# A change to a kernel

A Trainium2 kernel in Tile for eight cores. Each change is traced through the code before it is run; then its result is given, and at the end why.

## The inputs

From the reference program:

~~~python
kernel_name = 'mk_seq_postln_d1_jaxref_r8_28d2cb'
~~~

The reference program's inputs, by name, type and shape, before any split over the cores:

~~~text
L0_attn_x: bfloat16 [4, 1024, 128]
L0_attn_W_Q: bfloat16 [128, 128]
L0_attn_W_K: bfloat16 [128, 128]
L0_attn_W_V: bfloat16 [128, 128]
L0_attn_W_O: bfloat16 [128, 128]
L0_ffn_Wg: bfloat16 [128, 8]
L0_ffn_bg: bfloat16 [8]
L0_ffn_W1: bfloat16 [8, 128, 512]
L0_ffn_b1: bfloat16 [8, 512]
L0_ffn_W2: bfloat16 [8, 512, 128]
L0_ffn_b2: bfloat16 [8, 128]
~~~

## The kernel

This version passes the check below.

~~~python
import numpy as np
from contextlib import ExitStack
from concourse import bass, mybir
from concourse.masks import make_identity
BF = mybir.dt.bfloat16
F32 = mybir.dt.float32
A = mybir.AluOpType
F = mybir.ActivationFunctionType
AX = mybir.AxisListType
B, S, D, H, DK, E, HID = 4, 1024, 128, 16, 8, 8, 512
NQ = 512
SC = 1.0 / float(np.sqrt(8.0))
def input_shard_spec():
    return {"L0_attn_x": (("core_a", "core_b"), None, None)}
def _bf16(a):
    import ml_dtypes
    return np.ascontiguousarray(a.astype(np.float32)).astype(ml_dtypes.bfloat16)
def _tables():
    theta = 1.0 / 10000.0 ** (np.arange(0, DK, 2, dtype=np.float32) / DK)
    ang = np.arange(S, dtype=np.float32)[None, :] * theta.astype(np.float32)[:, None]
    cos, sin = np.cos(ang), np.sin(ang)
    cos8 = np.concatenate([cos, cos], 0)
    sin8 = np.concatenate([-sin, sin], 0)
    ktab = np.tile(np.concatenate([cos8, cos8, sin8, sin8], 0), (4, 1))
    qfull = np.tile(np.concatenate([cos8, sin8, cos8, sin8], 0), (4, 1))
    per = np.zeros((2, 128, NQ + 64), np.float32)
    rowid = np.zeros((2, 128, 4), np.float32)
    for p in range(2):
        q = np.arange(NQ)
        rows = 4 * (q // 2) + 2 * p + q % 2
        per[p, :, :256] = qfull[:, rows[:256]]
        per[p, :, 256:320] = rows[None, :64] >= np.arange(128)[:, None]
        per[p, :, 320:] = qfull[:, rows[256:]]
        rowid[p] = rows.reshape(4, 128).T
    return _bf16(ktab), _bf16(per), rowid
class K:
    pass
def kernel(tc, ins, outs):
    nc = tc.nc
    x = ins["L0_attn_x"]
    out = outs[0]
    ktab_np, per_np, rowid_np = _tables()
    ktab_d = nc.inline_tensor(ktab_np, name="ktab")
    per_d = nc.inline_tensor(per_np, name="pertab")
    rowid_d = nc.inline_tensor(rowid_np, name="rowidtab")
    st = ExitStack()
    with st:
        cp = st.enter_context(tc.sbuf_pool(name="const", bufs=1))
        wp = st.enter_context(tc.sbuf_pool(name="work", bufs=3))
        pa = st.enter_context(tc.psum_pool(name="pacc", bufs=2))
        att = ExitStack()
        pp = att.enter_context(tc.psum_pool(name="ps", bufs=3))
        cache = {}
        def acc_tile(shape, dt, name):
            return pa.tile(shape, dt, name=name, tag="acc")
        def ct(shape, dt, name):
            if name not in cache:
                cache[name] = cp.tile(shape, dt, name=name)
            return cache[name]
        par_pe = nc.tensor.partition_id() % 2
        wqk = cp.tile([128, 2, D], BF, name="wqk")
        xk = cp.tile([128, 8, D], BF, name="xk")
        xkv = x[0].rearrange("(t s) d -> s t d", s=128)
        nc.sync.dma_start(xk[:, 0:4, :], xkv[:, 0:4, :])
        nc.scalar.dma_start(wqk[:, 0, :], ins["L0_attn_W_Q"][:, :])
        nc.scalar.dma_start(wqk[:, 1, :], ins["L0_attn_W_K"][:, :])
        pid = nc.sync.partition_id()
        par = pid % 2
        ktab = cp.tile([128, S], BF, name="ktabs")
        per = cp.tile([128, NQ + 64], BF, name="per")
        nc.sync.dma_start(per[:, 0:320], per_d[bass.ds(par, 1), :, 0:320].rearrange("o a b -> (o a) b"))
        nc.scalar.dma_start(ktab[:, 0:512], ktab_d[:, 0:512])
        wv = cp.tile([128, D], BF, name="wv")
        nc.sync.dma_start(wv[:], ins["L0_attn_W_V"][:, :])
        nc.sync.dma_start(xk[:, 4:8, :], xkv[:, 4:8, :])
        nc.sync.dma_start(ktab[:, 512:1024], ktab_d[:, 512:1024])
        nc.sync.dma_start(per[:, 320:576], per_d[bass.ds(par, 1), :, 320:576].rearrange("o a b -> (o a) b"))
        wo = cp.tile([128, D], BF, name="wo")
        nc.sync.dma_start(wo[:], ins["L0_attn_W_O"][:, :])
        xq = cp.tile([128, 2, 2, D], BF, name="xq")
        xv = x[0].rearrange("(h k p m) d -> p k h (m d)", h=2, p=2, m=2)
        nc.sync.dma_start(xq[:].rearrange("k h m d -> k h (m d)"), xv[bass.ds(par, 1)].rearrange("o k h f -> (o k) h f"))
        rowid = cp.tile([128, 4], F32, name="rowid")
        nc.sync.dma_start(rowid[:], rowid_d[bass.ds(par, 1)].rearrange("o a b -> (o a) b"))
        wg = cp.tile([128, E], BF, name="wg")
        nc.sync.dma_start(wg[:], ins["L0_ffn_Wg"][:, :])
        wgr0 = cp.tile([128, E], BF, name="wgr0")
        nc.sync.dma_start(wgr0[:], ins["L0_ffn_Wg"][0:1, :].rearrange("a b -> (a b)").partition_broadcast(128))
        b2 = cp.tile([E, D], BF, name="b2")
        nc.sync.dma_start(b2[:], ins["L0_ffn_b2"][:, :])
        w1 = cp.tile([128, E, HID], BF, name="w1")
        nc.sync.dma_start(w1[:], ins["L0_ffn_W1"][:, :, :].rearrange("e f h -> f e h"))
        w1r0 = cp.tile([128, E, HID], BF, name="w1r0")
        nc.sync.dma_start(w1r0[:], ins["L0_ffn_W1"][:, 0, :].partition_broadcast(128))
        w2 = cp.tile([128, E, 4, D], BF, name="w2")
        nc.sync.dma_start(w2[:], ins["L0_ffn_W2"][:, :, :].rearrange("e (c h) f -> h e c f", h=128))
        ident = cp.tile([128, 128], BF, name="ident")
        make_identity(nc, ident[:])
        va = cp.tile([128, 8, H, 9], BF, name="va")
        nc.gpsimd.memset(va[:, :, :, 8], 1.0)
        odd_bufs = []
        for g in range(4):
            ob = cp.tile([128, 2, 4, 128], BF, name=f"odd{g}")
            nc.gpsimd.memset(ob[:, :, :, 0:64], 0.0)
            odd_bufs.append(ob)
        onec = cp.tile([128, 1], BF, name="onec")
        nc.gpsimd.memset(onec[:], 1.0)
        mhalf = cp.tile([128, 2], F32, name="mhalf")
        nc.gpsimd.memset(mhalf[:], -0.5)
        iot = cp.tile([128, 2, E], F32, name="iot")
        nc.gpsimd.iota(iot[:], pattern=[[0, 2], [1, E]], base=0, channel_multiplier=0, allow_small_or_imprecise_dtypes=True)
        mask = per[:, 256:320]
        x1h, x1l = [], []
        for part in range(2):
            th = cp.tile([128, 2, 128], BF, name=f"x1h{part}")
            nc.gpsimd.memset(th[:, :, 0:1], 1.0)
            tl = cp.tile([128, 2, 128], BF, name=f"x1l{part}")
            nc.gpsimd.memset(tl[:, :, 0:1], 0.0)
            x1h.append(th)
            x1l.append(tl)
        wgd = cp.tile([128, E], F32, name="wgd")
        wgh = cp.tile([128, E], BF, name="wgh")
        wgl = cp.tile([128, E], BF, name="wgl")
        nc.gpsimd.tensor_tensor(wgd[:], wg[:], wgr0[:], op=A.subtract)
        nc.gpsimd.tensor_copy(wgh[:], wgd[:])
        nc.gpsimd.tensor_tensor(wgl[:], wgd[:], wgh[:], op=A.subtract)
        nc.gpsimd.dma_start(wgh[0:1], ins["L0_ffn_bg"][:][None, :])
        pq = cp.tile([128, H, 2, 2, 8], BF, name="pq")
        pk = cp.tile([128, H, 2, 2, 8], BF, name="pk")
        idv = ident[:].rearrange("d (h e) -> d h e", e=8)
        wqp0 = cp.tile([128, 2, 128], BF, name="wqp0")
        wqpr = cp.tile([128, 2, 384], BF, name="wqpr")
        xT = cp.tile([128, S], BF, name="xT")
        wvT = cp.tile([128, 128], BF, name="wvT")
        woT = cp.tile([128, 128], BF, name="woT")
        q2 = cp.tile([128, 4, NQ], BF, name="q2")
        k2 = cp.tile([128, 4, S], BF, name="k2")
        xTq = xT[:].rearrange("d (k p m) -> d k p m", p=2, m=2)
        def build_perm(a, b):
            for r in range(2):
                nc.vector.tensor_copy(pq[:, a:b, r, 0, :], idv[:, a:b])
                nc.vector.tensor_copy(pq[:, a:b, r, 1, 0:4], idv[:, a:b, 4:8])
                nc.vector.tensor_copy(pq[:, a:b, r, 1, 4:8], idv[:, a:b, 0:4])
            for r in range(2):
                nc.vector.tensor_copy(pk[:, a:b, 0, r, :], idv[:, a:b])
                nc.vector.tensor_copy(pk[:, a:b, 1, r, 0:4], idv[:, a:b, 4:8])
                nc.vector.tensor_copy(pk[:, a:b, 1, r, 4:8], idv[:, a:b, 0:4])
        def pad_weights(ps, a, b, dst):
            for i, pm in enumerate((pq, pk)):
                nc.tensor.matmul(ps, lhsT=wqk[:, i, :], rhs=pm[:, a:b].rearrange("d h a b e -> d (h a b e)"), start=True, stop=True) if False else \
                    nc.tensor.matmul(ps[:, i, 0:32 * (b - a)], lhsT=wqk[:, i, :], rhs=pm[:, a:b].rearrange("d h a b e -> d (h a b e)"), start=True, stop=True)
            nc.scalar.copy(dst[:], ps[:, :, 0:32 * (b - a)])
        def xtrans(h):
            ps = acc_tile([128, 4, 128], BF, "xT_ps")
            for t in range(4):
                nc.tensor.transpose(ps[:, t, :], xk[:, 4 * h + t, :], ident[:])
            nc.vector.tensor_copy(xT[:, h * 512:(h + 1) * 512], ps[:].rearrange("d t s -> d (t s)"))
        def wtrans(dst, src, copy):
            ps = acc_tile([128, 128], BF, "wt_ps")
            nc.tensor.transpose(ps[:], src[:], ident[:])
            copy(dst[:], ps[:])
        def wpad(i, g):
            return wqp0[:, i, :] if g == 0 else wqpr[:, i, (g - 1) * 128:g * 128]
        def project(g, h):
            ps = pp.tile([128, 2, 512], F32, name="pj", tag="sc")
            nc.tensor.matmul(ps[:, 0, 0:256].rearrange("p (k o m) -> p k o m", o=1, m=2), lhsT=wpad(0, g),
                             rhs=xTq[:, 128 * h:128 * h + 128, bass.ds(par_pe, 1), :],
                             start=True, stop=True)
            nc.tensor.matmul(ps[:, 1, :], lhsT=wpad(1, g), rhs=xT[:, h * 512:(h + 1) * 512], start=True, stop=True)
            nc.vector.tensor_tensor(q2[:, g, h * 256:(h + 1) * 256], ps[:, 0, 0:256], per[:, h * 320:h * 320 + 256], op=A.mult)
            nc.vector.tensor_tensor(k2[:, g, h * 512:(h + 1) * 512], ps[:, 1, :], ktab[:, h * 512:(h + 1) * 512], op=A.mult)
        def vproj(h, copy):
            ps = acc_tile([128, 4, 128], F32, "pv")
            for t in range(4):
                tt = 4 * h + t
                nc.tensor.matmul(ps[:, t, :], lhsT=xT[:, tt * 128:(tt + 1) * 128], rhs=wvT[:], start=True, stop=True)
            copy(va[:, 4 * h:4 * h + 4, :, 0:8], ps[:].rearrange("s t (h e) -> s t h e", e=8))
        o = cp.tile([128, 4, 128], BF, name="o")
        rz = cp.tile([128, 2, 2, H], F32, name="rz")
        class Acc:
            def __init__(self, part):
                self.t = None
                self.part = part
            def pv(self, lhsT, t, c, h):
                first = self.t is None
                if first:
                    self.t = acc_tile([128, 2, H, 9], F32, f"acc{self.part}")
                nc.tensor.matmul(self.t[:, c, h, :], lhsT=lhsT, rhs=va[:, t, h, :],
                                 start=first, stop=True, skip_group_check=True)
            def normalize(self):
                part = self.part
                nc.vector.reciprocal(rz[:, part], self.t[:, :, :, 8])
                nc.vector.tensor_tensor(o[:, 2 * part:2 * part + 2, :].rearrange("p c (j e) -> p c j e", e=8),
                                        self.t[:, :, :, 0:8],
                                        rz[:, part].unsqueeze(3).broadcast_to([128, 2, H, 8]), op=A.mult)
        def unit(acc, g, jp, pieces, masked):
            base = 2 * acc.part
            sc = pp.tile([128, 2, 512], F32, name="sc", tag="sc")
            for (t, co, qo, n) in pieces:
                for jj in range(2):
                    j = 2 * jp + jj
                    nc.tensor.matmul(sc[:, jj, co:co + n],
                                     lhsT=k2[32 * j:32 * j + 32, g, t * 128:(t + 1) * 128],
                                     rhs=q2[32 * j:32 * j + 32, g, qo:qo + n],
                                     start=True, stop=True)
            pt = wp.tile([128, 2, 512], BF, name="pt", bufs=6)
            nc.scalar.activation(pt[:], sc[:], F.Exp, scale=SC)
            def msk():
                v = pt[:].rearrange("p j (a b) -> p j a b", b=128)[:, :, 0:4:3, 0:64]
                mv = mask.rearrange("p (a b c) -> p a b c", a=1, b=1).broadcast_to([128, 2, 2, 64])
                nc.vector.tensor_tensor(v, v, mv, op=A.mult)
            def fin():
                for (t, co, qo, n) in pieces:
                    for c in range(n // 128):
                        for jj in range(2):
                            acc.pv(pt[:, jj, co + c * 128:co + c * 128 + 128], t, qo // 128 + c - base, 4 * g + 2 * jp + jj)
            return (msk if masked else None), fin
        def odd_unit(acc, gp, jp):
            part = acc.part
            sc = pp.tile([128, 2, 512], F32, name="sco", tag="sc")
            for gg in range(2):
                for i in range(2):
                    t = 4 * part + 2 * i + 1
                    for jj in range(2):
                        j = 2 * jp + jj
                        nc.tensor.matmul(sc[:, jj, gg * 128 + 64 * i:gg * 128 + 64 * i + 64],
                                         lhsT=k2[32 * j:32 * j + 32, 2 * gp + gg, t * 128:(t + 1) * 128],
                                         rhs=q2[32 * j:32 * j + 32, 2 * gp + gg, 64 * t:64 * t + 64],
                                         start=True, stop=True)
            pt = odd_bufs[2 * gp + jp]
            v = pt[:, :, :, 64:128]
            nc.scalar.activation(v, sc[:, :, 0:256].rearrange("p j (i c) -> p j i c", i=4), F.Exp, scale=SC)
            def msk():
                mv = mask.rearrange("p (a b c) -> p a b c", a=1, b=1).broadcast_to([128, 2, 4, 64])
                nc.vector.tensor_tensor(v, v, mv, op=A.mult)
            def fin():
                for gg in range(2):
                    for i in range(2):
                        for jj in range(2):
                            acc.pv(pt[:, jj, 2 * gg + i, :], 4 * part + 2 * i + 1, i, 4 * (2 * gp + gg) + 2 * jp + jj)
            return msk, fin
        UA = [(0, 0, 0, 256), (1, 256, 128, 128), (2, 384, 128, 128)]
        UB = [[(0, 0, 256, 256), (1, 256, 256, 256)],
              [(2, 0, 256, 256), (3, 256, 256, 256)],
              [(4, 0, 256, 256), (5, 256, 384, 128), (6, 384, 384, 128)]]
        masks, pvs_ = [], []
        def step(mf=None):
            if mf is not None:
                masks.append(mf[0])
                pvs_.append(mf[1])
        def drain(nm, npv):
            while len(masks) > nm:
                f = masks.pop(0)
                if f is not None:
                    f()
            while len(pvs_) > npv:
                pvs_.pop(0)()
        accA, accB = Acc(0), Acc(1)
        ET = mybir.EngineType
        st.enter_context(tc.manual_schedule(engines={ET.PE, ET.DVE, ET.Activation}))
        build_perm(0, 4)
        build_perm(4, 16)
        xtrans(0)
        pad_weights(acc_tile([128, 2, 128], F32, "wps0"), 0, 4, wqp0)
        project(0, 0)
        pad_weights(pp.tile([128, 2, 512], F32, name="wps", tag="sc"), 4, 16, wqpr)
        wtrans(wvT, wv, nc.scalar.copy)
        vproj(0, nc.scalar.copy)
        U = lambda g, jp: step(unit(accA, g, jp, UA, True))
        O = lambda gp, jp: step(odd_unit(accA, gp, jp))
        U(0, 0)
        project(1, 0)
        U(0, 1)
        drain(1, 2)
        U(1, 0)
        project(2, 0)
        drain(1, 2)
        U(1, 1)
        drain(1, 2)
        O(0, 0)
        project(3, 0)
        drain(1, 2)
        O(0, 1)
        drain(1, 2)
        U(2, 0)
        xtrans(1)
        drain(1, 2)
        U(2, 1)
        drain(1, 2)
        U(3, 0)
        project(0, 1)
        drain(1, 2)
        U(3, 1)
        vproj(1, nc.vector.tensor_copy)
        drain(1, 2)
        O(1, 0)
        drain(1, 2)
        O(1, 1)
        drain(1, 2)
        def prep_w1():
            nc.gpsimd.tensor_tensor(w1[:], w1[:], w1r0[:], op=A.subtract)
            nc.gpsimd.dma_start(w1[0:1], ins["L0_ffn_b1"][:, :][None, :, :])
        prep_w1()
        T = [K(), K()]
        def lnstats(src, nm):
            stt = ct([128, 2, 6], F32, f"st{nm}")
            mv = ct([128, 2, 2], F32, f"mv{nm}")
            rs = ct([128, 2], F32, f"rs{nm}")
            for m in range(2):
                nc.vector.bn_stats(stt[:, m, :], src[:, m, :])
            for m in range(2):
                nc.vector.bn_aggr(mv[:, m, :], stt[:, m, :])
            nc.vector.tensor_scalar(rs[:], mv[:, :, 1], 1e-5, None, op0=A.add)
            nc.gpsimd.tensor_tensor(rs[:], rs[:], mhalf[:], op=A.pow)
            return mv, rs
        def post(part):
            k = T[part]
            n = str(part)
            oT_ps = acc_tile([128, 2, 128], BF, "oT_ps")
            for c in range(2):
                nc.tensor.transpose(oT_ps[:, c, :], o[:, 2 * part + c, :], ident[:])
            oT = ct([128, 256], BF, "oT" + n)
            nc.vector.tensor_copy(oT[:], oT_ps[:].rearrange("p c q -> p (c q)"))
            yield
            oTv = oT[:].rearrange("e (k m) -> e m k", m=2)
            y_ps = acc_tile([128, 2, 128], F32, "y_ps")
            for m in range(2):
                nc.tensor.matmul(y_ps[:, m, :], lhsT=oTv[:, m, :], rhs=woT[:], start=True, stop=True)
            xr = ct([128, 2, 128], F32, "xr" + n)
            nc.vector.tensor_tensor(xr[:], y_ps[:], xq[:, part], op=A.add)
            mv, rs = lnstats(xr, "a" + n)
            yield
            xh, xl = x1h[part], x1l[part]
            for m in range(2):
                nc.vector.tensor_scalar(xh[:, m, 1:128], xr[:, m, 1:128], mv[:, m, 0:1], rs[:, m:m + 1], op0=A.subtract, op1=A.mult)
            xT_ps = acc_tile([128, 2, 2, 128], BF, "xlT_ps")
            for m in range(2):
                nc.tensor.transpose(xT_ps[:, 0, m, :], xh[:, m, :], ident[:])
            k.x1 = ct([128, 2, 128], F32, "x1" + n)
            for m in range(2):
                nc.vector.tensor_scalar(k.x1[:, m, :], xr[:, m, :], mv[:, m, 0:1], rs[:, m:m + 1], op0=A.subtract, op1=A.mult)
            nc.vector.tensor_tensor(xl[:, :, 1:128], k.x1[:, :, 1:128], xh[:, :, 1:128], op=A.subtract)
            yield
            for m in range(2):
                nc.tensor.transpose(xT_ps[:, 1, m, :], xl[:, m, :], ident[:])
            k.xf = ct([128, 2, 2, 128], BF, "xf" + n)
            nc.vector.tensor_copy(k.xf[:], xT_ps[:])
            yield
            lg_ps = acc_tile([128, 2, E], F32, "lg_ps")
            for m in range(2):
                nc.tensor.matmul(lg_ps[:, m, :], lhsT=k.xf[:, 0, m, :], rhs=wgh[:], start=True, stop=False)
                nc.tensor.matmul(lg_ps[:, m, :], lhsT=k.xf[:, 0, m, :], rhs=wgl[:], start=False, stop=False)
                nc.tensor.matmul(lg_ps[:, m, :], lhsT=k.xf[:, 1, m, :], rhs=wgh[:], start=False, stop=True)
            lg = ct([128, 2, E], F32, "lg" + n)
            nc.vector.tensor_copy(lg[:], lg_ps[:])
            mx = ct([128, 2, 8], F32, "mx" + n)
            ix = ct([128, 2, 8], mybir.dt.uint32, "ix" + n)
            for m in range(2):
                nc.vector.max(mx[:, m, :], lg[:, m, :])
            ex = ct([128, 2, E], F32, "exl" + n)
            th = ct([128, 2, E], F32, "th" + n)
            nc.vector.tensor_tensor(ex[:], lg[:], mx[:, :, 0:1].broadcast_to([128, 2, E]), op=A.subtract)
            nc.scalar.activation(th[:], ex[:], F.Tanh, scale=0.5)
            for m in range(2):
                nc.vector.max_index(ix[:, m, :], mx[:, m, :], lg[:, m, :])
            ixf = ct([128, 2, 2], F32, "ixf" + n)
            nc.vector.tensor_copy(ixf[:], ix[:, :, 0:2])
            yield
            m0 = ct([128, 2, E], F32, "m0" + n)
            m1 = ct([128, 2, E], F32, "m1" + n)
            nc.vector.tensor_tensor(m0[:], iot[:], ixf[:, :, 0:1].broadcast_to([128, 2, E]), op=A.is_equal)
            nc.vector.tensor_tensor(m1[:], iot[:], ixf[:, :, 1:2].broadcast_to([128, 2, E]), op=A.is_equal)
            nc.vector.tensor_tensor(m0[:], m0[:], m1[:], op=A.add)
            nc.vector.tensor_scalar(ex[:], th[:], -1.0, 1.0, op0=A.mult, op1=A.add)
            nc.vector.reciprocal(ex[:], ex[:])
            nc.vector.scalar_tensor_tensor(ex[:], th[:], 1.0, ex[:], op0=A.add, op1=A.mult)
            nc.vector.tensor_tensor(m0[:], m0[:], ex[:], op=A.mult)
            sm = ct([128, 2, 2], F32, "sm" + n)
            nc.vector.tensor_reduce(sm[:, 0, :], ex[:], op=A.add, axis=AX.X)
            nc.vector.tensor_reduce(sm[:, 1, :], m0[:], op=A.add, axis=AX.X)
            den = ct([128, 2], F32, "den" + n)
            nc.vector.scalar_tensor_tensor(den[:], sm[:, 0, :], 1e-8, sm[:, 1, :], op0=A.mult, op1=A.add)
            nc.vector.reciprocal(den[:], den[:])
            k.sel = ct([128, 2, E], F32, "sel" + n)
            nc.vector.tensor_tensor(k.sel[:], m0[:], den[:].unsqueeze(2).broadcast_to([128, 2, E]), op=A.mult)
            selb = ct([128, 2, E], BF, "selb" + n)
            nc.vector.tensor_copy(selb[:], k.sel[:])
            yield
            sT_ps = acc_tile([E, 2, 128], BF, "sT_ps")
            for m in range(2):
                nc.tensor.transpose(sT_ps[:, m, :], selb[:, m, :], ident[:])
            sT = ct([E, 2, 128], BF, "sT" + n)
            nc.vector.tensor_copy(sT[:], sT_ps[:])
            yield
            bb_ps = acc_tile([128, 2, 128], F32, "bb_ps")
            for m in range(2):
                nc.tensor.matmul(bb_ps[:, m, :], lhsT=sT[:, m, :], rhs=b2[:], start=True, stop=True)
            k.ac = ct([128, 2, 128], F32, "ac" + n)
            nc.vector.tensor_tensor(k.ac[:], bb_ps[:], k.x1[:], op=A.add)
        def run(gen, n=99):
            for _ in range(n):
                if next(gen, StopIteration) is StopIteration:
                    break
        post0 = post(0)
        nu = 0
        for g in range(4):
            for jp in range(2):
                for ui, u in enumerate(UB):
                    if nu >= 4:
                        run(post0, 1)
                    step(unit(accB, g, jp, u, ui == 2))
                    nu += 1
                    drain(1, 2)
                    if nu == 2:
                        accA.normalize()
                    if nu == 3:
                        wtrans(woT, wo, nc.vector.tensor_copy)
                    if jp == 0 and ui == 2 and g < 3:
                        project(g + 1, 1)
            if g % 2 == 1:
                for jp in range(2):
                    step(odd_unit(accB, g // 2, jp))
                    drain(1, 2)
        run(post0)
        att.close()
        ph = st.enter_context(tc.psum_pool(name="phid", bufs=2, reuse_waits="tile"))
        every = cp.tile([128, 2, 8, 256], BF, name="every")
        ov = out[:, :, :].rearrange("b (h k p m) d -> h k b (p m d)", h=2, p=2, m=2)
        def w1_mm(part, e, ps=None):
            xf2 = T[part].xf[:, 0].rearrange("f m k -> f (m k)")
            if ps is None:
                ps = ph.tile([128, 4, 256], F32, name="hps", tag="hps")
            for c in range(4):
                nc.tensor.matmul(ps[:, c, :], lhsT=w1[:, e, c * 128:(c + 1) * 128], rhs=xf2, start=True, stop=True)
            return ps
        def gelu(ps, hT=None):
            if hT is None:
                hT = wp.tile([128, 4, 256], BF, name="hT", bufs=4)
            nc.scalar.activation(hT[:], ps[:], F.Gelu_apprx_tanh)
            return hT
        def w2_mm(part, e, hT):
            k = T[part]
            yo = ph.tile([128, 2, 128], F32, name="yo", tag="yo")
            for m in range(2):
                for c in range(4):
                    nc.tensor.matmul(yo[:, m, :], lhsT=hT[:, c, m * 128:(m + 1) * 128], rhs=w2[:, e, c, :], start=(c == 0), stop=(c == 3))
            for m in range(2):
                nc.vector.scalar_tensor_tensor(k.ac[:, m, :], yo[:, m, :], k.sel[:, m, e:e + 1], k.ac[:, m, :], op0=A.mult, op1=A.add)
        def finish(part):
            fin = cp.tile([128, 2, 128], BF, name=f"fin{part}")
            src = T[part].ac
            mv, rs = lnstats(src, f"b{part}")
            for m in range(2):
                nc.vector.tensor_scalar(fin[:, m, :], src[:, m, :], mv[:, m, 0:1], rs[:, m:m + 1], op0=A.subtract, op1=A.mult)
            with tc.collective(replica_groups=[list(range(8))], shared_outs=[every[:, part]], sems=1) as cc:
                (recv,) = cc.sems
                cc.remote_dma_broadcast_einops(every[:, part], fin[:].rearrange("p m d -> p (m d)"), remote_sem=recv, repeat="R p f -> S p R f")
                cc.wait_inc(recv, 16, acquire=[every[:, part]])
            nc.sync.dma_start(ov[part], every[:, part].rearrange("k (b p) f -> k b (p f)", p=2))
        def slow_attention():
            kid = ct([128, S], F32, "kid")
            nc.gpsimd.iota(kid[:], pattern=[[1, S]], base=0, channel_multiplier=0, allow_small_or_imprecise_dtypes=True)
            k2x = ct([32, H, S], BF, "k2x")
            q2x = ct([32, H, NQ], BF, "q2x")
            for j in range(4):
                nc.sync.dma_start(k2x[:, 4 * j:4 * j + 4, :], k2[32 * j:32 * j + 32, :, :])
                nc.sync.dma_start(q2x[:, 4 * j:4 * j + 4, :], q2[32 * j:32 * j + 32, :, :])
            mb = ct([128, S], F32, "mb")
            ssb = ct([128, S], F32, "ssb")
            pb = ct([128, S], BF, "pb")
            ptb = ct([128, 8, 128], BF, "ptb")
            vh = ct([128, 8, 9], BF, "vh")
            nm = ct([128, 1], F32, "nm")
            rr = ct([128, 1], F32, "rr")
            for j in range(4):
                with tc.For_i(0, 4, 1) as g:
                    nc.vector.tensor_copy(vh[:], va[:, :, bass.ds(4 * g + j, 1), :].rearrange("p t o e -> p t (o e)"))
                    with tc.For_i(0, 4, 1) as c:
                        nc.vector.tensor_scalar(mb[:], kid[:], rowid[:, bass.ds(c, 1)], -3.0e38, op0=A.is_gt, op1=A.mult)
                        for k0 in range(0, S, 512):
                            sps = acc_tile([128, 512], F32, "s_ps")
                            nc.tensor.matmul(sps[:], lhsT=q2x[:, bass.ds(4 * j + g, 1), bass.ds(c * 128, 128)].rearrange("r o q -> r (o q)"),
                                             rhs=k2x[:, bass.ds(4 * j + g, 1), k0:k0 + 512].rearrange("r o q -> r (o q)"), start=True, stop=True)
                            nc.vector.tensor_tensor(ssb[:, k0:k0 + 512], sps[:], mb[:, k0:k0 + 512], op=A.add)
                        nc.vector.tensor_reduce(nm[:], ssb[:], op=A.max, axis=AX.X)
                        nc.vector.tensor_scalar(nm[:], nm[:], -SC, None, op0=A.mult)
                        nc.scalar.activation(pb[:], ssb[:], F.Exp, bias=nm[:], scale=SC)
                        tps = acc_tile([128, 8, 128], BF, "t_ps")
                        for t in range(8):
                            nc.tensor.transpose(tps[:, t, :], pb[:, t * 128:(t + 1) * 128], ident[:])
                        nc.vector.tensor_copy(ptb[:], tps[:])
                        pvs = acc_tile([128, 9], F32, "pv_ps")
                        for t in range(8):
                            nc.tensor.matmul(pvs[:], lhsT=ptb[:, t, :], rhs=vh[:, t, :], start=(t == 0), stop=(t == 7))
                        nc.vector.reciprocal(rr[:], pvs[:, 8:9])
                        nc.vector.tensor_scalar(o[:, bass.ds(c, 1), bass.ds(32 * g + 8 * j, 8)].rearrange("p o e -> p (o e)"), pvs[:, 0:8], rr[:], None, op0=A.mult)
        flag = cp.tile([1, 1], mybir.dt.int32, name="flag")
        def check_flag():
            rzf = rz[:].rearrange("p a c h -> p (a c h)")
            ok1 = cp.tile([128, 64], BF, name="ok1")
            ok2 = cp.tile([128, 64], BF, name="ok2")
            nc.vector.tensor_scalar(ok1[:], rzf, 1e-30, None, op0=A.is_ge)
            nc.vector.scalar_tensor_tensor(ok2[:], rzf, 1e20, ok1[:], op0=A.is_le, op1=A.mult)
            cps = acc_tile([1, 64], F32, "cnt_ps")
            nc.tensor.matmul(cps[:], lhsT=onec[:], rhs=ok2[:], start=True, stop=True)
            cf = cp.tile([1, 1], F32, name="cntf")
            nc.vector.tensor_reduce(cf[:], cps[:], op=A.add, axis=AX.X)
            nc.vector.tensor_copy(flag[:], cf[:])
        hp, hT = {}, {}
        def expert_step(part, e, n=E):
            k = (part, e)
            hT[k] = gelu(hp[k])
            nxt = (part, e + 1) if e + 1 < E else (part + 1, 0)
            if nxt[0] < 2:
                hp[nxt] = w1_mm(*nxt)
            prv = (part, e - 1) if e > 0 else (part - 1, E - 1)
            if prv[0] >= 0:
                w2_mm(prv[0], prv[1], hT[prv])
        hp[0, 0] = w1_mm(0, 0)
        drain(0, 0)
        accB.normalize()
        hT[0, 0] = gelu(hp[0, 0])
        hp[0, 1] = w1_mm(0, 1)
        check_flag()
        expert_step(0, 1)
        post1 = post(1)
        for e in range(2, E):
            run(post1, 2)
            expert_step(0, e)
        run(post1)
        expert_step(1, 0)
        finish(0)
        for e in range(1, E):
            expert_step(1, e)
        w2_mm(1, E - 1, hT[1, E - 1])
        finish(1)
~~~

## The check

Each version is built for the chip and then run in the instruction-level simulator with its race detector on. The run must end, and the outputs must be finite and agree with the reference within bounds. A version can fail by a data race, a semaphore race, a deadlock, NaN or inf, wrong values, a read of memory that it has not written, or a refusal by the build. The simulator fills memory that was never written with NaN and refuses most reads of bytes that still belong to an earlier tile. Tile gives a tile its slot at its first write; tiles of one tag take their slots in the order in which the code first writes them, while other ready work may be reordered; a deadlock over slots is found when the kernel is built. The race detector takes semaphore waits and drains, with what follows from them, as order. Queue order serves between TensorE's matmuls and transposes, except in the row-tile case below; on another engine it does not order a compute instruction's write after an earlier compute instruction's read, whatever the distance. It also counts as data races, when nothing orders them, two engines on one PSUM bank and 32-partition quadrant, reads included; two matmuls from different row tiles of one tiling mode into one bank and quadrant; and two Pool instructions in which different Q7 cores both read or both write the same 16 partitions, the cores being counted from each operand's start partition. A wait on an engine's compute instruction covers its earlier compute instructions. Most reads of SBUF or PSUM bytes last written under another tensor's name are refused, padding included.

## Change 1, to the kernel above

~~~diff
--- before.py
+++ after.py
@@ -57,6 +57,8 @@
             if name not in cache:
                 cache[name] = cp.tile(shape, dt, name=name)
             return cache[name]
+        ET = mybir.EngineType
+        st.enter_context(tc.manual_schedule(engines={ET.PE, ET.DVE, ET.Activation}))
         par_pe = nc.tensor.partition_id() % 2
         wqk = cp.tile([128, 2, D], BF, name="wqk")
         xk = cp.tile([128, 8, D], BF, name="xk")
@@ -162,13 +164,24 @@
         def wpad(i, g):
             return wqp0[:, i, :] if g == 0 else wqpr[:, i, (g - 1) * 128:g * 128]
         def project(g, h):
-            ps = pp.tile([128, 2, 512], F32, name="pj", tag="sc")
-            nc.tensor.matmul(ps[:, 0, 0:256].rearrange("p (k o m) -> p k o m", o=1, m=2), lhsT=wpad(0, g),
-                             rhs=xTq[:, 128 * h:128 * h + 128, bass.ds(par_pe, 1), :],
-                             start=True, stop=True)
-            nc.tensor.matmul(ps[:, 1, :], lhsT=wpad(1, g), rhs=xT[:, h * 512:(h + 1) * 512], start=True, stop=True)
-            nc.vector.tensor_tensor(q2[:, g, h * 256:(h + 1) * 256], ps[:, 0, 0:256], per[:, h * 320:h * 320 + 256], op=A.mult)
-            nc.vector.tensor_tensor(k2[:, g, h * 512:(h + 1) * 512], ps[:, 1, :], ktab[:, h * 512:(h + 1) * 512], op=A.mult)
+            if g == 0 and h == 0:
+                ps = pp.tile([128, 2, 512], F32, name="pj", tag="sc")
+            def kk():
+                pk_ = ps[:, 1, :] if g == 0 and h == 0 else acc_tile([128, 512], F32, "pjk")[:]
+                nc.tensor.matmul(pk_, lhsT=wpad(1, g), rhs=xT[:, h * 512:(h + 1) * 512], start=True, stop=True)
+                nc.vector.tensor_tensor(k2[:, g, h * 512:(h + 1) * 512], pk_, ktab[:, h * 512:(h + 1) * 512], op=A.mult)
+            def qq():
+                pq_ = ps[:, 0, 0:256] if g == 0 and h == 0 else acc_tile([128, 256], F32, "pjq")[:]
+                nc.tensor.matmul(pq_.rearrange("p (k o m) -> p k o m", o=1, m=2), lhsT=wpad(0, g),
+                                 rhs=xTq[:, 128 * h:128 * h + 128, bass.ds(par_pe, 1), :],
+                                 start=True, stop=True)
+                nc.vector.tensor_tensor(q2[:, g, h * 256:(h + 1) * 256], pq_, per[:, h * 320:h * 320 + 256], op=A.mult)
+            if g == 0 and h == 0:
+                qq()
+                kk()
+            else:
+                kk()
+                qq()
         def vproj(h, copy):
             ps = acc_tile([128, 4, 128], F32, "pv")
             for t in range(4):
@@ -193,61 +206,65 @@
                 nc.vector.tensor_tensor(o[:, 2 * part:2 * part + 2, :].rearrange("p c (j e) -> p c j e", e=8),
                                         self.t[:, :, :, 0:8],
                                         rz[:, part].unsqueeze(3).broadcast_to([128, 2, H, 8]), op=A.mult)
-        def unit(acc, g, jp, pieces, masked):
+        def pair(acc, g, pieces, masked):
             base = 2 * acc.part
-            sc = pp.tile([128, 2, 512], F32, name="sc", tag="sc")
+            sc = [pp.tile([128, 2, 512], F32, name="sc", tag="sc") for _ in range(2)]
             for (t, co, qo, n) in pieces:
-                for jj in range(2):
-                    j = 2 * jp + jj
-                    nc.tensor.matmul(sc[:, jj, co:co + n],
+                for j in range(4):
+                    nc.tensor.matmul(sc[j // 2][:, j % 2, co:co + n],
                                      lhsT=k2[32 * j:32 * j + 32, g, t * 128:(t + 1) * 128],
                                      rhs=q2[32 * j:32 * j + 32, g, qo:qo + n],
                                      start=True, stop=True)
-            pt = wp.tile([128, 2, 512], BF, name="pt", bufs=6)
-            nc.scalar.activation(pt[:], sc[:], F.Exp, scale=SC)
-            def msk():
-                v = pt[:].rearrange("p j (a b) -> p j a b", b=128)[:, :, 0:4:3, 0:64]
-                mv = mask.rearrange("p (a b c) -> p a b c", a=1, b=1).broadcast_to([128, 2, 2, 64])
-                nc.vector.tensor_tensor(v, v, mv, op=A.mult)
-            def fin():
-                for (t, co, qo, n) in pieces:
-                    for c in range(n // 128):
-                        for jj in range(2):
-                            acc.pv(pt[:, jj, co + c * 128:co + c * 128 + 128], t, qo // 128 + c - base, 4 * g + 2 * jp + jj)
-            return (msk if masked else None), fin
-        def odd_unit(acc, gp, jp):
+            res = []
+            for jp in range(2):
+                pt = wp.tile([128, 2, 512], BF, name="pt", bufs=6)
+                nc.scalar.activation(pt[:], sc[jp][:], F.Exp, scale=SC)
+                def msk(pt=pt):
+                    v = pt[:].rearrange("p j (a b) -> p j a b", b=128)[:, :, 0:4:3, 0:64]
+                    mv = mask.rearrange("p (a b c) -> p a b c", a=1, b=1).broadcast_to([128, 2, 2, 64])
+                    nc.vector.tensor_tensor(v, v, mv, op=A.mult)
+                def fin(pt=pt, jp=jp):
+                    for (t, co, qo, n) in pieces:
+                        for c in range(n // 128):
+                            for jj in range(2):
+                                acc.pv(pt[:, jj, co + c * 128:co + c * 128 + 128], t, qo // 128 + c - base, 4 * g + 2 * jp + jj)
+                res.append((msk if masked else None, fin))
+            return res
+        def odd_pair(acc, gp):
             part = acc.part
-            sc = pp.tile([128, 2, 512], F32, name="sco", tag="sc")
+            sc = [pp.tile([128, 2, 512], F32, name="sco", tag="sc") for _ in range(2)]
             for gg in range(2):
                 for i in range(2):
                     t = 4 * part + 2 * i + 1
-                    for jj in range(2):
-                        j = 2 * jp + jj
-                        nc.tensor.matmul(sc[:, jj, gg * 128 + 64 * i:gg * 128 + 64 * i + 64],
+                    for j in range(4):
+                        nc.tensor.matmul(sc[j // 2][:, j % 2, gg * 128 + 64 * i:gg * 128 + 64 * i + 64],
                                          lhsT=k2[32 * j:32 * j + 32, 2 * gp + gg, t * 128:(t + 1) * 128],
                                          rhs=q2[32 * j:32 * j + 32, 2 * gp + gg, 64 * t:64 * t + 64],
                                          start=True, stop=True)
-            pt = odd_bufs[2 * gp + jp]
-            v = pt[:, :, :, 64:128]
-            nc.scalar.activation(v, sc[:, :, 0:256].rearrange("p j (i c) -> p j i c", i=4), F.Exp, scale=SC)
-            def msk():
-                mv = mask.rearrange("p (a b c) -> p a b c", a=1, b=1).broadcast_to([128, 2, 4, 64])
-                nc.vector.tensor_tensor(v, v, mv, op=A.mult)
-            def fin():
-                for gg in range(2):
-                    for i in range(2):
-                        for jj in range(2):
-                            acc.pv(pt[:, jj, 2 * gg + i, :], 4 * part + 2 * i + 1, i, 4 * (2 * gp + gg) + 2 * jp + jj)
-            return msk, fin
+            res = []
+            for jp in range(2):
+                pt = odd_bufs[2 * gp + jp]
+                v = pt[:, :, :, 64:128]
+                nc.scalar.activation(v, sc[jp][:, :, 0:256].rearrange("p j (i c) -> p j i c", i=4), F.Exp, scale=SC)
+                def msk(v=v):
+                    mv = mask.rearrange("p (a b c) -> p a b c", a=1, b=1).broadcast_to([128, 2, 4, 64])
+                    nc.vector.tensor_tensor(v, v, mv, op=A.mult)
+                def fin(pt=pt, jp=jp):
+                    for gg in range(2):
+                        for i in range(2):
+                            for jj in range(2):
+                                acc.pv(pt[:, jj, 2 * gg + i, :], 4 * part + 2 * i + 1, i, 4 * (2 * gp + gg) + 2 * jp + jj)
+                res.append((msk, fin))
+            return res
         UA = [(0, 0, 0, 256), (1, 256, 128, 128), (2, 384, 128, 128)]
         UB = [[(0, 0, 256, 256), (1, 256, 256, 256)],
               [(2, 0, 256, 256), (3, 256, 256, 256)],
               [(4, 0, 256, 256), (5, 256, 384, 128), (6, 384, 384, 128)]]
         masks, pvs_ = [], []
-        def step(mf=None):
-            if mf is not None:
-                masks.append(mf[0])
-                pvs_.append(mf[1])
+        def step(res):
+            for m_, f_ in res:
+                masks.append(m_)
+                pvs_.append(f_)
         def drain(nm, npv):
             while len(masks) > nm:
                 f = masks.pop(0)
@@ -256,47 +273,32 @@
             while len(pvs_) > npv:
                 pvs_.pop(0)()
         accA, accB = Acc(0), Acc(1)
-        ET = mybir.EngineType
-        st.enter_context(tc.manual_schedule(engines={ET.PE, ET.DVE, ET.Activation}))
         build_perm(0, 4)
-        build_perm(4, 16)
         xtrans(0)
         pad_weights(acc_tile([128, 2, 128], F32, "wps0"), 0, 4, wqp0)
+        build_perm(4, 16)
         project(0, 0)
         pad_weights(pp.tile([128, 2, 512], F32, name="wps", tag="sc"), 4, 16, wqpr)
-        wtrans(wvT, wv, nc.scalar.copy)
-        vproj(0, nc.scalar.copy)
-        U = lambda g, jp: step(unit(accA, g, jp, UA, True))
-        O = lambda gp, jp: step(odd_unit(accA, gp, jp))
-        U(0, 0)
+        step(pair(accA, 0, UA, True))
+        wtrans(wvT, wv, nc.vector.tensor_copy)
         project(1, 0)
-        U(0, 1)
-        drain(1, 2)
-        U(1, 0)
+        vproj(0, nc.vector.tensor_copy)
+        drain(1, 3)
+        step(pair(accA, 1, UA, True))
         project(2, 0)
-        drain(1, 2)
-        U(1, 1)
-        drain(1, 2)
-        O(0, 0)
+        drain(1, 3)
+        step(odd_pair(accA, 0))
         project(3, 0)
-        drain(1, 2)
-        O(0, 1)
-        drain(1, 2)
-        U(2, 0)
+        drain(1, 3)
+        step(pair(accA, 2, UA, True))
         xtrans(1)
-        drain(1, 2)
-        U(2, 1)
-        drain(1, 2)
-        U(3, 0)
+        drain(1, 3)
+        step(pair(accA, 3, UA, True))
         project(0, 1)
-        drain(1, 2)
-        U(3, 1)
+        drain(1, 3)
+        step(odd_pair(accA, 1))
         vproj(1, nc.vector.tensor_copy)
-        drain(1, 2)
-        O(1, 0)
-        drain(1, 2)
-        O(1, 1)
-        drain(1, 2)
+        drain(1, 3)
         def prep_w1():
             nc.gpsimd.tensor_tensor(w1[:], w1[:], w1r0[:], op=A.subtract)
             nc.gpsimd.dma_start(w1[0:1], ins["L0_ffn_b1"][:, :][None, :, :])
@@ -310,8 +312,7 @@
                 nc.vector.bn_stats(stt[:, m, :], src[:, m, :])
             for m in range(2):
                 nc.vector.bn_aggr(mv[:, m, :], stt[:, m, :])
-            nc.vector.tensor_scalar(rs[:], mv[:, :, 1], 1e-5, None, op0=A.add)
-            nc.gpsimd.tensor_tensor(rs[:], rs[:], mhalf[:], op=A.pow)
+            nc.gpsimd.tensor_scalar(rs[:], mv[:, :, 1], 1e-5, -0.5, op0=A.add, op1=A.pow)
             return mv, rs
         def post(part):
             k = T[part]
@@ -333,6 +334,7 @@
             xh, xl = x1h[part], x1l[part]
             for m in range(2):
                 nc.vector.tensor_scalar(xh[:, m, 1:128], xr[:, m, 1:128], mv[:, m, 0:1], rs[:, m:m + 1], op0=A.subtract, op1=A.mult)
+            yield
             xT_ps = acc_tile([128, 2, 2, 128], BF, "xlT_ps")
             for m in range(2):
                 nc.tensor.transpose(xT_ps[:, 0, m, :], xh[:, m, :], ident[:])
@@ -402,36 +404,39 @@
                 if next(gen, StopIteration) is StopIteration:
                     break
         post0 = post(0)
-        nu = 0
+        np_ = 0
         for g in range(4):
-            for jp in range(2):
-                for ui, u in enumerate(UB):
-                    if nu >= 4:
-                        run(post0, 1)
-                    step(unit(accB, g, jp, u, ui == 2))
-                    nu += 1
-                    drain(1, 2)
-                    if nu == 2:
-                        accA.normalize()
-                    if nu == 3:
-                        wtrans(woT, wo, nc.vector.tensor_copy)
-                    if jp == 0 and ui == 2 and g < 3:
-                        project(g + 1, 1)
+            for ui, u in enumerate(UB):
+                if np_ >= 5:
+                    run(post0, 1)
+                step(pair(accB, g, u, ui == 2))
+                np_ += 1
+                if np_ <= 3:
+                    project(np_, 1)
+                drain(1, 3)
+                if np_ == 2:
+                    accA.normalize()
+                if np_ == 4:
+                    wtrans(woT, wo, nc.vector.tensor_copy)
             if g % 2 == 1:
-                for jp in range(2):
-                    step(odd_unit(accB, g // 2, jp))
-                    drain(1, 2)
+                step(odd_pair(accB, g // 2))
+                drain(1, 3)
         run(post0)
         att.close()
         ph = st.enter_context(tc.psum_pool(name="phid", bufs=2, reuse_waits="tile"))
         every = cp.tile([128, 2, 8, 256], BF, name="every")
         ov = out[:, :, :].rearrange("b (h k p m) d -> h k b (p m d)", h=2, p=2, m=2)
+        def wsl(w, e, c):
+            if isinstance(e, int):
+                return w[:, e, c, :] if w is w2 else w[:, e, c]
+            v = w[:, bass.ds(e, 1)]
+            return v[:, 0, c, :] if w is w2 else v[:, 0, c]
         def w1_mm(part, e, ps=None):
             xf2 = T[part].xf[:, 0].rearrange("f m k -> f (m k)")
             if ps is None:
                 ps = ph.tile([128, 4, 256], F32, name="hps", tag="hps")
             for c in range(4):
-                nc.tensor.matmul(ps[:, c, :], lhsT=w1[:, e, c * 128:(c + 1) * 128], rhs=xf2, start=True, stop=True)
+                nc.tensor.matmul(ps[:, c, :], lhsT=wsl(w1, e, slice(c * 128, (c + 1) * 128)), rhs=xf2, start=True, stop=True)
             return ps
         def gelu(ps, hT=None):
             if hT is None:
@@ -443,9 +448,9 @@
             yo = ph.tile([128, 2, 128], F32, name="yo", tag="yo")
             for m in range(2):
                 for c in range(4):
-                    nc.tensor.matmul(yo[:, m, :], lhsT=hT[:, c, m * 128:(m + 1) * 128], rhs=w2[:, e, c, :], start=(c == 0), stop=(c == 3))
-            for m in range(2):
-                nc.vector.scalar_tensor_tensor(k.ac[:, m, :], yo[:, m, :], k.sel[:, m, e:e + 1], k.ac[:, m, :], op0=A.mult, op1=A.add)
+                    nc.tensor.matmul(yo[:, m, :], lhsT=hT[:, c, m * 128:(m + 1) * 128], rhs=wsl(w2, e, c), start=(c == 0), stop=(c == 3))
+            for m in range(2):
+                nc.vector.scalar_tensor_tensor(k.ac[:, m, :], yo[:, m, :], (k.sel[:, m, e:e + 1] if isinstance(e, int) else k.sel[:, m, bass.ds(e, 1)]), k.ac[:, m, :], op0=A.mult, op1=A.add)
         def finish(part):
             fin = cp.tile([128, 2, 128], BF, name=f"fin{part}")
             src = T[part].ac
@@ -501,6 +506,7 @@
             ok2 = cp.tile([128, 64], BF, name="ok2")
             nc.vector.tensor_scalar(ok1[:], rzf, 1e-30, None, op0=A.is_ge)
             nc.vector.scalar_tensor_tensor(ok2[:], rzf, 1e20, ok1[:], op0=A.is_le, op1=A.mult)
+            yield
             cps = acc_tile([1, 64], F32, "cnt_ps")
             nc.tensor.matmul(cps[:], lhsT=onec[:], rhs=ok2[:], start=True, stop=True)
             cf = cp.tile([1, 1], F32, name="cntf")
@@ -521,12 +527,14 @@
         accB.normalize()
         hT[0, 0] = gelu(hp[0, 0])
         hp[0, 1] = w1_mm(0, 1)
-        check_flag()
-        expert_step(0, 1)
+        chk = check_flag()
+        run(chk, 1)
         post1 = post(1)
-        for e in range(2, E):
-            run(post1, 2)
+        run(post1, 1)
+        for e in range(1, E):
             expert_step(0, e)
+            run(chk, 1)
+            run(post1, 1)
         run(post1)
         expert_step(1, 0)
         finish(0)
~~~

### Trace

1. Hunks in order.
 - `manual_schedule` for PE, DVE and Activation is entered before `par_pe`.
 - `project` is split into `kk`/`qq`, in one-bank `acc` tiles except for (0,0).
 - `unit`/`odd_unit` become `pair`/`odd_pair`: two `sc` tiles, four row tiles, two exps.
 - `step` takes a list.
 - The prologue is reordered, with `drain(1, 3)`.
 - `lnstats` does add and pow in one Pool `tensor_scalar`.
 - `post` has one more yield.
 - The part-B loop is counted in pairs by `np_`.
 - `wsl` wraps the expert weights.
 - `check_flag` becomes a generator, and the expert loop runs from 1.

2. Fixed order from the start. Do PE, DVE and ACT meet anything early that needs a later instruction of the same queue? DVE begins with `build_perm(0, 4)`, which needs `ident` from the identity built before it. PE begins with `xtrans(0)`, which needs `xk` and `ident`. `pad_weights(..., 0, 4, wqp0)` reads only `pm[:, 0:4]`, so moving `build_perm(4, 16)` behind it leaves nothing unwritten. The second `pad_weights` reads 4..16 after that build. `wqpr` is copied before `project(1, 0)`. Order is by data flow; only slots could close a cycle.

3. `project`. For (0,0) `ps` is bound before `qq()` and `kk()`; elsewhere the conditional never evaluates `ps`. The q half uses bank 0 and the k half bank 1 of `ps`, so DVE reading q beside PE writing k is on different banks. Otherwise `pjk` is 512 fp32, exactly 2 KiB, and `pjq` is 1 KiB: one bank each. DVE reads one PSUM input with an SBUF table.

4. Row tiles in `pair`. Do row tiles 0..3 share a bank? `sc[j // 2][:, j % 2, co:co + n]` sends j=0,1 to the two banks of the first tile and j=2,3 to those of the second: four banks. A later piece uses the same row tile for the same bank. When a slot changes from j=0 to j=2, the first write waits for the previous ACT exp, which itself waited for its matmuls, so the row tiles are ordered through ACT. UA fills 0..256, 256..384 and 384..512; each UB list fills 512; the odd tiles fill 0..256 and only that is read. No unwritten PSUM is exp'ed.

5. `sc` slots: three of two banks, plus two `acc` banks, eight in all. `ps` takes one, `wps` the second, pair 0 the third and then the first (read by DVE in `project(0, 0)`). Pair 1 takes the slot of `wps`, read by the ACT copy, then a slot whose exp stands earlier in code. Each release precedes the new first write, so nothing cycles here.

6. `pt` has six buffers. After a drain at most three fins wait; `pair` makes two more, five live. The exp's slot therefore waits only for fins already emitted. Are masks applied before their fins? `drain(1, 3)` leaves one mask, that of the newest half, while the fins run are at least three behind. The closures bind `pt=pt`, `jp=jp`, `v=v`, so late binding does not mix the halves.

7. Accumulators against the two `acc` slots. After step 1 two fins wait; step 2 gives four, so one is run and accA is first written, after `vproj(0)` wrote `va`. From then one slot is accA's and the other serves `pjk`, `pjq`, `xT_ps`, `pv` one at a time, each read before the next. After six steps three fins of accA wait. At `np_` 1: five, two run. At `np_` 2: five again, the last accA fin and then the first accB fin run, before `accA.normalize()`. Is that a deadlock? accB takes the slot of `pjq` of `project(2, 1)`, whose DVE reader is already emitted. normalize needs only accA's matmuls, earlier on PE. At `np_` 3 `pjk` takes accA's slot, freed by normalize. Two live at most, so no cycle. accB's `start` clears its own bank, not accA's.

8. Data readiness. `project(1..3, 0)` precede pairs 1..3; `odd_pair(accA, 0)` reads g=0,1 and `odd_pair(accA, 1)` g=2,3, all projected. `project(0, 1)` follows `xtrans(1)`, and `project(1..3, 1)` come at `np_` 1..3, before g=1 at pair 4. `vproj(1)` precedes all accB fins. `odd_bufs` are written again by exps after accA's fins are emitted; the PE read is a tracked dependency.

9. `post`. post0 starts when `np_` is 5, after normalize at 2 and `woT` at 4. It has eight yields: seven runs in the loop, the remainder by `run(post0)`. `xT_ps` stays live across a yield beside accB, but only a `pair` and `drain` come between and make no new `acc` tile. `xf` exists before `w1_mm(0, 0)`.

10. Expert tail. post1 runs one segment, then one after each e=1..6, so seven before `expert_step(0, 7)` calls `w1_mm(1, 0)`. `xf` comes in segment five, so it is set. `run(post1)` sets `ac` before `w2_mm(1, 0)`. `chk` writes `ok1`, `ok2`, then after e=1 does the matmul; further `run(chk, 1)` calls meet an exhausted generator and break. `cnt_ps` comes between segments one and two, when `oT_ps` is read and accB normalized. `wsl` with integer e gives the same slices.

11. Pool `tensor_scalar`: `mv[:, :, 1]` and `rs` are SBUF fp32, so the ban on PSUM for Pool is not touched. `mv` is written by `bn_aggr` on DVE and `rs` read by DVE: cross-engine, semaphores by Tile. Operands start at partition 0, so each core keeps its 16 partitions. The ALU op pow was already run on Pool as tensor_tensor; whether the fused immediate form is accepted, the Trainium skill does not say. Value (var + 1e-5)^-0.5 is unchanged.

12. Weighing. No slot cycle, shared bank or unwritten read was found. The riskiest access is accB's first write before accA's normalize, closed by DVE's earlier read of `pjq` and by only two live tiles. The remaining doubt is the fused pow on Pool and early manual order. The forecast is a pass.

Verdict before the run: it passes the check (chance of passing: 83 in 100).

### Result

The version was refused by the build.

~~~text
AssertionError: tensor_scalar on nc.gpsimd: op0=add and op1=pow must each be one of bypass, add, subtract, mult, max, min, is_equal, is_gt, is_ge, is_le, is_lt, the Pool engine's TENSOR_SCALAR op set (neuron-cc: NCC_IXCG966 "Instruction engine check failed (Pool)"; a bit-vector op pair is a Vector-engine-only form there, NCC_IBIR766). not_equal and the bit-vector ops run on nc.vector.tensor_scalar; divide, pow, mod and abs_max on neither engine's tensor_scalar
~~~

## Trying a fix

Step 11 of the trace left open whether the fused immediate form is accepted on Pool; the message answers no. Its op0=add is in the Pool set, its op1=pow is not, and the line is `nc.gpsimd.tensor_scalar(rs[:], mv[:, :, 1], 1e-5, -0.5, op0=A.add, op1=A.pow)` in `lnstats`. A repair must supply the power by another instruction.

~~~diff
--- before.py
+++ after.py
@@ -313,5 +313,6 @@
             for m in range(2):
                 nc.vector.bn_aggr(mv[:, m, :], stt[:, m, :])
-            nc.gpsimd.tensor_scalar(rs[:], mv[:, :, 1], 1e-5, -0.5, op0=A.add, op1=A.pow)
+            nc.gpsimd.tensor_scalar(rs[:], mv[:, :, 1], 1e-5, None, op0=A.add)
+            nc.gpsimd.tensor_tensor(rs[:], rs[:], mhalf[:], op=A.pow)
             return mv, rs
         def post(part):
~~~

The Pool `tensor_scalar` now carries only add, which the message lists, and pow returns to the `tensor_tensor` with `mhalf` that the passing kernel ran. Both halves stay on Pool, as the change wanted. Both instructions start at partition 0, so each Q7 core keeps its own partitions. The build stopped here, so later parts, slots under early manual order and the row tiles above all, are still untested; that is the main risk. Chance of passing: 77 in 100.

The patched version passed the check.

The run confirms that the add alone on Pool and pow through `tensor_tensor` build and pass, and that slots and row tiles, in doubt beforehand, raise no fault; the patched version was not run on a chip. The patch cures the fault and gives up only the fusion, keeping both operations on Pool. No other `nc.gpsimd.tensor_scalar` is printed, so nothing else needs mending.

## Why change 1 failed

The rule is that each op of a Pool `tensor_scalar` must belong to that instruction's own set. It comes from the build's message, which refuses pow in VectorE's `tensor_scalar` too, so moving the fused line there would not help. Before the change, pow ran only in `tensor_tensor` with its exponent read from `mhalf`, and the add stood alone.

On a chip. The build refuses this version, so no program exists and nothing reaches a chip.

The trace in hindsight. Step 11 reached the right line and went wrong there. It tested memory, dtype and partitions, and noted that pow "was already run on Pool as tensor_tensor", but left the legality of the fused immediate form open. Step 12 named it only as a remaining doubt before forecasting a pass. Acceptance of pow in `tensor_tensor` was allowed to weigh for `tensor_scalar`, though these are different instructions with different op sets.

The printed code held a warning: the earlier version kept a whole tile, `mhalf`, filled by `nc.gpsimd.memset(mhalf[:], -0.5)`, and put the add in a separate VectorE instruction. A constant exponent spread into a tensor suggests that the immediate form was not available; it does not prove it.

On recount, the slot, accumulator, `pt` and generator counts in steps 5, 6, 7, 9 and 10 hold, and the patched version keeps those parts of the change.

To carry over. When a change fuses two instructions into a Pool `tensor_scalar`, check each of `op0` and `op1` against that instruction's own op set on that engine; an op accepted by `tensor_tensor` there, as pow is here, is no evidence for `tensor_scalar`.
